# A change to a kernel

A Trainium2 kernel in raw Bass. Each change is traced through the code before it is run; then its result is given, and at the end why.

## The inputs

From the reference program:

~~~python
kernel_name = 'mk_perceiver_d2_seqx_r8_4f14db'
~~~

The reference program's inputs, by name, type and shape:

~~~text
x: float32 [1, 128, 512]
ctx_4096: float32 [1, 2048, 512]
L0_xattn_Wq: float32 [512, 4096]
L0_xattn_Wk: float32 [512, 512]
L0_xattn_Wv: float32 [512, 512]
L0_xattn_Wo: float32 [4096, 512]
L0_attn_wq_a: float32 [128, 512]
L0_attn_q_a_ln_w: float32 [128]
L0_attn_wq_b: float32 [4096, 128]
L0_attn_wkv_a: float32 [96, 512]
L0_attn_kv_a_ln_w: float32 [32]
L0_attn_wkv_b: float32 [6144, 32]
L0_attn_wo: float32 [512, 4096]
L0_ffn_gate_w: float32 [513, 3]
L0_ffn_gate_b: float32 [3]
L0_ffn_w1: float32 [3, 512, 512]
L0_ffn_b1: float32 [3, 512]
L0_ffn_w2: float32 [3, 512, 512]
L0_ffn_b2: float32 [3, 512]
L1_xattn_Wq: float32 [512, 4096]
L1_xattn_bq: float32 [4096]
L1_xattn_Wkv: float32 [512, 2048]
L1_xattn_bkv: float32 [2048]
L1_xattn_Wo: float32 [4096, 512]
L1_xattn_bo: float32 [512]
L1_attn_in_proj_w: float32 [18560, 512]
L1_attn_conv_w: float32 [10240, 1, 4]
L1_attn_conv_b: float32 [10240]
L1_attn_dt_bias: float32 [128]
L1_attn_A_log: float32 [128]
L1_attn_D: float32 [128]
L1_attn_norm_w: float32 [8192]
L1_attn_out_proj_w: float32 [512, 8192]
L1_ffn_weight: float32 [512, 512]
L1_ffn_bias: float32 [512]
L1_ffn_gate_w: float32 [8, 512]
L1_ffn_in_channel_scale: float32 [8, 512]
L1_ffn_out_channel_scale: float32 [8, 512]
~~~

## The kernel

This version passes the check below. Parts that the changes do not touch are left out, as marked.

~~~python
import math
from contextlib import ExitStack
import concourse.bass as bass
from concourse import mybir
ALU = mybir.AluOpType
ACT = mybir.ActivationFunctionType
AX = mybir.AxisListType
F32 = mybir.dt.float32
F32R = mybir.dt.float32r
P = 128
TOK = 128
D = 512
DC = D // P
CTX = 2048
NHEAD = 32
# ... lines 16 to 21 left out
class Tally:
    def __init__(self, before=()):
        self.before, self.count = dict(before), {}
    def add(self, name, by=1):
        self.count[name] = self.count.get(name, 0) + by
    def local(self, name):
        return self.count.get(name, 0)
    def at(self, name, back=0):
        return self.before.get(name, 0) + self.count.get(name, 0) - back
# ... lines 31 to 134 left out
                plan += [("PV", g, i - 1)]
                plan += [] if ahead or i <= POOL_TILES else [("COL", g, i - 1)]
            if g and 1 <= i <= 4:
                plan += [("WO", g - 1, i - 1)] if i > 2 else []
                plan += [("XADD", g - 1, i - 1)]
            plan += evictions
        if ahead:
            plan += boundary(g, h, [e for k in next_values for e in both(values(k, g))])
        else:
            plan += [("HOLD", g), ("COLS", g), ("INV", g)]
            plan += [e for j in range(4) for e in (("WO", g, j), ("XADD", g, j))]
    return plan
SIGNALS = {
    "CTX": {},
    "LATENT": {},
    "NORM": {},
    "XTURN": {},
    "XOUT": {},
    "TURNED": {},
    "COL": {},
    "WK": {"wk_hi": 1, "wk_lo": 1},
    "WV": {"wv_hi": 2, "wv_lo": 2},
    "QA": {"work": 1, "q_part": 1},
    "QB": {"q_part": 1},
    "QC": {"q_part": 1},
    "QCOL": {"q_col": 1},
    "QHI": {"q_hi": 1},
    "QLO": {"q_lo": 1},
    "K": {"work": 1, "k_full": 1},
    "KOUT": {"k_hi": 1, "k_lo": 1},
    "V": {"work": 1, "v_full": 1},
    "VOUT": {"v_out": 1},
    "S": {"s_full": 1},
    "KEEP": {"s_kept": 1},
    "MAX": {"s_max": 1},
    "TURN": {"work": 1, "m_turned": 1},
    "NEG": {"m_neg": 1},
    "ROW": {"m_row": 1},
    "SUB": {"subs": 1},
    "EXP": {"exps": 1},
    "SUM": {"sums": 1},
    "PV": {"pv": 1},
    "HOLD": {"held": 1},
    "COLS": {"e_cols": 1},
    "INV": {"e_inv": 1},
    "WO": {"work": 1, "wo_part": 1},
    "XADD": {"x_sum": 1},
}
ITEMS = {"WK": 1, "WV": 2, "QA": 4, "WO": 1}
STEPS = {
    "pe_steps": [("m_latent", 1), ("m_aT_full", 1), ("e_means", 1), ("e_logits", 1), ("e_chosen", 1),
                 ("s_dt_full", 1), ("s_cb_full", 2), ("f_logits", 1), ("f_rT_full", 1), ("f_scales", 2),
                 ("f_xT_full", 1), ("f_out_full", 1)],
    "act_steps": [("latent_hi", 1), ("m_sq", 2), ("m_aT_ready", 1), ("e_abs", 1), ("e_exp", 1), ("s_dt_abs", 1),
                  ("s_dt_exp", 1), ("s_a_exp", 1), ("s_dt_ln", 1),
                  ("f_sign_ready", 1), ("f_exp", 1), ("f_rT_ready", 1), ("f_os_ready", 1), ("f_xT_ready", 1)],
    "early_loads0": [("ctx_part1", 16), ("e_w2_in0", 16)],
    "early_loads1": [("ctx_part2", 16), ("e_w2_in1", 16)],
    "early_loads2": [("ctx_part3", 16), ("e_w2_in2", 16)],
    "dve_steps": [("latent_lo", 1), ("m_var", 1), ("m_a_ready", 1), ("m_x_sum", 1),
                  ("e_weighed", 1), ("e_ratio", 1), ("e_neg_max", 1), ("e_choice", 1), ("e_x_sum", 1),
# ... lines 196 to 202 stand in the diff
SHARED = {}
for _carrier, _signals in STEPS.items():
    _before = 0
    for _name, _times in _signals:
        SHARED[_name] = (_carrier, _before)
        _before += _times
def build(nc, a, out):
    where = [-(-nc.sbuf_base // 64) * 64]
    def place(name, shape, dt=F32, at=None):
        size = 4
        for n in shape[1:]:
            size *= n
        offset = where[0] if at is None else at
        t = nc.alloc_sbuf_tensor_at(name, shape, dt, offset=offset)
        assert offset + size <= nc.sbuf_usable_end, (name, offset + size)
        if at is None:
            where[0] = offset + -(-size // 32) * 32
        return t
    with ExitStack() as ctx:
        sems = {}
        def sem(name):
            name = SHARED.get(name, (name, 0))[0]
            if name not in sems:
                sems[name] = ctx.enter_context(nc.semaphore(name))
            return sems[name]
        def reach(name, times=1):
            return sem(name), SHARED.get(name, (name, 0))[1] + times
        banks = ctx.enter_context(nc.psum_tensor("banks", [P, 8, 512], F32))
        NORM_BANK = 7
        const = place("const", [P, C_WIDTH])
        ident = const[:, C_IDENT:C_IDENT + P]
        ones = const[:, C_ONES:C_ONES + P]
        x = place("x", [TOK, D])
        xlnT = place("xlnT", [P, DC, TOK])
        ln = place("ln", [TOK, 24])
        minus_half = place("minus_half", [TOK, 8])
        rows = place("rows", [TOK, D])
        xln = rows
        where[0] += P * 4
        shared = where[0]
        KMAX = CTX + TOK
        ctx_hi = place("ctx_hi", [P, DC, KMAX], F32R)
        ctx_lo = place("ctx_lo", [P, DC, KMAX], F32R)
        attn_base = where[0]
        values = place("values", [P, 17, 256])
        where[0] = attn_base + 2 * 17 * 256 * 4
        k_base = where[0]
        k_hi = place("k_hi", [P, KMAX], F32R)
        k_lo = place("k_lo", [P, KMAX], F32R)
        scores_base = where[0]
        scores = place("scores", [P, SLOTS, 512])
        q_base = where[0]
        q_hi = place("q_hi", [P, 512], F32R)
        q_lo = place("q_lo", [P, 512], F32R)
        heads = place("heads", [P, 4, TOK])
        pt_base = where[0]
        diag = place("diag", [P, 4, P])
        ring = place("ring", [P, RING, 512])
        bias_far = place("bias_far", [P, 2, 256])
        wk_base = where[0]
        wk_hi = place("wk_hi", [P, DC, P], F32R)
        wk_lo = place("wk_lo", [P, DC, P], F32R)
        wv_hi = place("wv_hi", [P, DC, 256], F32R)
        wv_lo = place("wv_lo", [P, DC, 256], F32R)
        norm_base = where[0]
        bias_near = place("bias_near", [P, 2, 256])
        top_base = where[0]
        top = place("top", [P, 512])
        total = place("total", [P, 512])
        stat = place("stat", [P, 8])
        bias_q = place("bias_q", [P, NHEAD])
        bias_k = place("bias_k", [P, 8])
        WO_SLOTS = 10
        where[0] = attn_base
        m_wo = place("m_wo", [P, WO_SLOTS, D])
# ... lines 278 to 286 stand in the diff
        m_w2 = place("m_w2", [P, 8, D], at=scores_base + 17408)
        m_wkbd = place("m_wkbd", [P, 16, 64], at=q_base)
        m_wabs = place("m_wabs", [P, NHEAD * 32], at=top_base)
        where[0] = pt_base
        m_q = place("m_q", [TOK, 2, 4, 96])
        m_qT = place("m_qT", [P, 2, 512])
        where[0] = wk_base - 8192
        m_p = place("m_p", [TOK, 3, 4, P])
        m_a = place("m_a", [TOK, 224])
        where[0] = wk_base
        m_wa = place("m_wa", [P, DC, 224])
        m_wvc = place("m_wvc", [P, NHEAD, 32])
        m_wkc = place("m_wkc", [P, 16, 32])
        m_lnw = place("m_lnw", [P, 2])
        m_rot = place("m_rot", [TOK, 4, 4, 32])
        m_st = place("m_st", [TOK, 3, NHEAD])
        e_w1 = place("e_w1", [P, 3, DC, D], at=k_base)
        e_w2 = place("e_w2", [P, 3, DC, D], at=attn_base)
        e_act = place("e_act", [P, 3, DC, TOK], at=attn_base + 3 * DC * D * 4 + 2048)
        e_b2 = place("e_b2", [1, 3 * D], at=q_base)
        where[0] = attn_base + 33792
        e_gw = place("e_gw", [P, DC, 4])
        e_row = place("e_row", [1, 8 + P])
        e_b1 = place("e_b1", [P, 12])
        e_s = place("e_s", [TOK, 64])
        where[0] = shared
        NSLOT = 8
        s_w = place("s_w", [P, NSLOT, DC, D])
        s_acum = place("s_acum", [P, 3, 8, P])
        s_decay = place("s_decay", [P, 2, 8, P])
        s_mix = place("s_mix", [TOK, 2, 8, P])
        s_conv = place("s_conv", [P, 2, DC, TOK])
        s_tanh = place("s_tanh", [P, 2, DC, TOK])
        s_chan = place("s_chan", [P, 2, DC, TOK])
        s_hs = place("s_hs", [TOK, 2, 512])
        s_xch = place("s_xch", [TOK, 2, 512])
        s_gate = place("s_gate", [TOK, 2, 512])
        y_base = where[0]
        s_y = place("s_y", [TOK, 2, 512])
        s_g = place("s_g", [TOK, 2, 512])
        s_gT = place("s_gT", [P, 2, DC, TOK])
        s_sq = place("s_sq", [TOK, 512])
        xT_hi = place("xT_hi", [P, DC, TOK], F32R)
        xT_lo = place("xT_lo", [P, DC, TOK], F32R)
        gate_hi = place("gate_hi", [P, DC, D], F32R)
        gate_lo = place("gate_lo", [P, DC, D], F32R)
        s_bT = place("s_bT", [P, 8, TOK])
        s_cT = place("s_cT", [P, 8, TOK])
        s_cb = place("s_cb", [TOK, 8, TOK])
        s_cw = place("s_cw", [P, 80, 4])
        s_cbias = place("s_cbias", [P, 80])
        s_dt = place("s_dt", [TOK, 9, 128])
        s_acumT = place("s_acumT", [P, TOK])
        s_row = place("s_row", [1, 3 * 128])
        s_nw = place("s_nw", [P, 64])
        s_var = place("s_var", [TOK, 4, 16])
        s_squares = s_var[:, 0, :]
        f_w = place("f_w", [P, DC, D])
        f_sign = place("f_sign", [P, DC, D])
        f_gw = place("f_gw", [P, DC, 8])
# ... lines 347 to 358 left out
            nc.vector.tensor_scalar(ln[:, 8:9], ln[:, 7:8], EPS, None, ALU.add).then_inc(sem("ln_var"), 1)
# ... lines 360 to 364 left out
        def rsqrt_pool(pool, ready, count, v, y):
            pool.wait_ge(*reach(ready, count))
            nc.gpsimd.tensor_tensor(y, v, minus_half[:, 0:v.shape[1]], ALU.pow).then_inc(sem("root_guess"), 1)
# ... lines 368 to 435 left out
        def flat(ap):
            return ap.rearrange("p h n -> p (h n)")
# ... lines 438 to 442 left out
        class Cross:
# ... lines 444 to 453 left out
            def sem(self, name):
                return sem("x_" + name)
# ... lines 456 to 459 left out
            def totals(self):
                last = []
                self.walk(lambda e, t: last.append(t))
                return last[-1].count
# ... lines 464 to 477 left out
            def sync(self, sp):
# ... lines 479 to 499 left out
                def visit(e, t):
# ... lines 501 to 509 left out
                    elif e[0] == "WO":
# ... lines 511 to 520 left out
                        if L == 0 and n == NHEAD - 1:
                            mla_second_loads(sp)
                self.walk(visit)
            def pe(self, pe):
# ... lines 525 to 535 left out
                def visit(e, t):
# ... lines 537 to 612 left out
                    elif kind == "PV":
# ... lines 614 to 621 left out
                        pe.matmul(banks[:, OUT_BANKS[g % 2], :], values[:, tile, kv * P:(kv + 1) * P],
                                  scores[:, u % SLOTS, :], start=(tile == 0), stop=(tile == self.tiles - 1)
                                  ).then_inc(self.sem("pv"), 1)
# ... lines 625 to 643 left out
            def act(self, act, early=None):
                def visit(e, t):
# ... lines 646 to 689 left out
                    elif kind == "VOUT":
                        k, g = e[1:]
                        n = min(2, self.tiles - 2 * k)
                        if self.layer == 0:
                            act.wait_ge(self.sem("v_full"), t.at("v_full"))
                            if g >= 0:
                                act.wait_ge(self.sem("pv"), self.before.get("pv", 0) + g * self.tiles + 2 * k + n)
                            nc.scalar.activation(values[:, 2 * k:2 * k + n, :].rearrange("p t n -> p (t n)"),
                                                 self.value_bank[:, 0:256 * n], ACT.Copy).then_inc(self.sem("v_out"), 1)
                    elif kind == "KEEP":
                        u = self.unit(e)
                        act.wait_ge(self.sem("s_full"), t.at("s_full"))
                        if u >= SLOTS:
                            act.wait_ge(self.sem("pv"), self.before.get("pv", 0) + u - SLOTS + 1)
# ... lines 704 to 710 left out
                    elif kind == "HOLD":
                        act.wait_ge(self.sem("pv"), t.at("pv"))
                        if e[1]:
                            act.wait_ge(self.sem("wo_part"), t.at("wo_part"))
                        nc.scalar.activation(flat(heads[:]), banks[:, OUT_BANKS[e[1] % 2], :], ACT.Copy
                                             ).then_inc(self.sem("held"), 1)
                self.walk(visit, early)
            def dve(self, dve, early=None):
                def minus(out, in0, hi):
                    return nc.vector.tensor_tensor(out, in0, hi.bitcast(F32), ALU.subtract)
                def visit(e, t):
# ... lines 722 to 781 left out
                    elif kind == "VOUT" and self.layer == 1:
# ... lines 783 to 787 left out
                        if g >= 0:
                            dve.wait_ge(self.sem("pv"), self.before.get("pv", 0) + g * self.tiles + 2 * k + n)
# ... lines 790 to 828 left out
                        g, j = e[1:]
                        dve.wait_ge(self.sem("wo_part"), self.before.get("wo_part", 0) + 4 * g + j + 1)
                        dve.wait_ge(self.sem("e_inv"), t.at("e_inv"))
                        if t.local("XADD"):
                            dve.wait_ge(self.sem("x_sum"), t.at("x_sum"))
                        nc.vector.scalar_tensor_tensor(x[:], self.x_bank[j], stat[:, 4 + j:5 + j], x[:], ALU.mult, ALU.add
                                                       ).then_inc(self.sem("x_sum"), 1)
                self.walk(visit, early)
                if not early:
                    dve.wait_ge(self.sem("x_sum"), self.before.get("x_sum", 0) + 4 * GROUPS)
            def pool(self, pool):
                def visit(e, t):
                    if e[0] == "SUM":
                        u = self.unit(e)
                        pool.wait_ge(self.sem("exps"), self.before.get("exps", 0) + u + 1)
                        s = scores[:, u % SLOTS, :]
                        if e[2] == 0:
                            if e[1]:
                                pool.wait_ge(self.sem("e_cols"), t.at("e_cols"))
                            ins = nc.gpsimd.tensor_copy(total[:], s)
                        else:
                            pool.wait_ge(self.sem("sums"), t.at("sums"))
                            ins = nc.gpsimd.tensor_tensor(total[:], total[:], s, ALU.add)
                        ins.then_inc(self.sem("sums"), 1)
                self.walk(visit)
        cross = [Cross(0)]
        cross.append(Cross(1, cross[0]))
        MLA_SCALE = P ** -0.5 * (0.1 * math.log(128.0) + 1.0) ** 2
        QUADS = NHEAD // 4
        cos = const[:, C_COS:C_COS + 32]
        sin = const[:, C_SIN:C_SIN + 32]
        PRODUCT_BANK = (4, 6)
        attended = cross[0].totals()
        def heads_of(ap):
            return ap.rearrange("p (h n) -> p h n", h=4)
        def mla_first_loads(sp):
            sp.wait_ge(cross[0].sem("s_full"), attended["s_full"])
            sp.dma_start(flat(m_wkc[:]), a["m_wkc"]).then_inc(sem("m_wkv_in"), 16)
            sp.dma_start(flat(m_wvc[:]), a["m_wvc"]).then_inc(sem("m_wkv_in"), 16)
            sp.dma_start(m_wa[:], a["m_wa"].rearrange("(c p) n -> p c n", p=P)).then_inc(sem("m_wa_in"), 16)
            sp.dma_start(m_lnw[:, 0:1], a["m_lnq"]).then_inc(sem("m_wa_in"), 16)
            for j in range(4):
                sp.dma_start(m_lnw[32 * j:32 * j + 32, 1:2], a["m_lnkv"]).then_inc(sem("m_wa_in"), 16)
        def mla_second_loads(sp):
            sp.wait_ge(cross[0].sem("pv"), attended["pv"] - cross[0].tiles + 8)
            sp.wait_ge(cross[0].sem("sums"), attended["sums"] - POOL_TILES + 8)
            sp.dma_start(flat(m_wqn[:]), a["m_wqn"]).then_inc(sem("m_wq_in"), 16)
            sp.dma_start(m_wqpe[:], a["m_wqpe"]).then_inc(sem("m_wq_in"), 16)
        def mla_sync(sp):
            sp.wait_ge(cross[0].sem("pv"), attended["pv"])
            for h in range(NHEAD):
                if h >= WO_SLOTS:
                    sp.wait_ge(*reach("m_wo_used", h - WO_SLOTS + 1))
                sp.dma_start(m_wo[:, h % WO_SLOTS, :], a["m_wo"][h * P:(h + 1) * P, :]
                             ).then_inc(sem(f"m_wo_in{h % WO_SLOTS}"), 16)
                if h == WO_SLOTS:
                    moe_small_loads(sp)
            sp.wait_ge(*reach("m_wo_used", NHEAD))
            sp.wait_ge(*reach("m_wabs_full", 2))
            for e in range(3):
# ... lines 889 to 904 stand in the diff
                                   m_wkbd[:, 8 * half + k, :], start=True, stop=True)
                mm.then_inc(sem("m_wabs_full"), 1)
            def q_up(n):
                if n == 0:
                    pe.wait_ge(*reach("m_aT_ready", 1))
                    pe.wait_ge(*reach("m_wabs", 2))
                else:
                    pe.wait_ge(*reach("m_nope", n))
                    pe.wait_ge(*reach("m_q_ready", n))
                pe.matmul(banks[:, 2, 0:256], m_aT[:, 0, :], m_wqpe[:, 256 * n:256 * (n + 1)], start=True, stop=True)
                pe.matmul(banks[:, 2, 256:384], m_aT[:, 0, :], m_wabs[:, 128 * n:128 * (n + 1)],
                          start=True, stop=True).then_inc(sem("m_q_full"), 1)
            def queries(n):
                pe.wait_ge(*reach("m_nope", n + 1))
                pe.wait_ge(*reach("m_q_ready", n + 1))
                if n:
                    pe.wait_ge(*reach("m_qT_ready", n))
                for h in range(4):
                    mm = pe.transpose(banks[0:96, 3, h * P:(h + 1) * P], m_q[:, n % 2, h, :], ident)
                mm.then_inc(sem("m_qT_full"), 1)
            def scores(n):
                pe.wait_ge(*reach("m_qT_ready", n + 1))
                if n:
                    pe.wait_ge(*reach("m_masked", n))
                for h in range(4):
                    mm = pe.matmul(banks[:, 7, h * P:(h + 1) * P], m_qT[0:96, n % 2, h * P:(h + 1) * P],
                                   m_aT[0:96, 1, :], start=True, stop=True)
                mm.then_inc(sem("m_s_full"), 1)
            def turn_probs(n):
                pe.wait_ge(*reach("m_probs", n + 1))
                if n:
                    pe.wait_ge(*reach("m_pT_ready", n))
                for h in range(4):
                    mm = pe.transpose(banks[:, 5, h * P:(h + 1) * P], m_p[:, n % 3, h, :], ident)
# ... lines 939 to 961 stand in the diff
            mm.then_inc(sem("xln_turned"), 1)
            products(1)
            pe.wait_ge(*reach("xlnT_ready", 2))
            pe.wait_ge(*reach("m_wa_in", 96))
            for c in range(DC):
# ... lines 967 to 979 stand in the diff
                if n < QUADS:
# ... lines 981 to 996 stand in the diff
                nc.scalar.activation(m_wabs[:, 512 * half:512 * (half + 1)], banks[:, 2 + half, :],
                                     ACT.Copy).then_inc(sem("m_wabs"), 1)
            def product(q):
                act.wait_ge(*reach("m_wo_used", 4 * q + 4))
                nc.scalar.activation(m_w2[:, q, :], banks[:, PRODUCT_BANK[q % 2], :], ACT.Copy,
                                     scale=m_lnw[:, 1:2]).then_inc(sem("m_w2_ready"), 1)
            def nope(n):
                act.wait_ge(*reach("m_q_full", n + 1))
                if n >= 2:
                    act.wait_ge(*reach("m_qT_full", n - 1))
                nc.scalar.activation(m_q[:, n % 2, :, 64:96], heads_of(banks[:, 2, 256:384]),
# ... lines 1008 to 1031 stand in the diff
                    if n >= 2:
                        act.wait_ge(*reach("m_s_full", n - 1))
                    nc.scalar.activation(m_qT[0:96, n % 2, :], banks[0:96, 3, :],
                                         ACT.Copy).then_inc(sem("m_qT_ready"), 1)
                if n + 1 < QUADS:
                    nope(n + 1)
# ... lines 1038 to 1044 stand in the diff
                    act.wait_ge(*reach("m_neg_max", n + 1))
                    for h in range(4):
# ... lines 1047 to 1054 stand in the diff
                ins = nc.vector.tensor_tensor(t[k], v, per_head(w, heads, 32), ALU.mult)
            ins.then_inc(sem("m_turned"), 1)
            dve.wait_ge(*reach("m_turned", count + 1))
            nc.vector.tensor_tensor(first, t[0], t[1], ALU.subtract)
            return nc.vector.tensor_tensor(second, t[2], t[3], ALU.add)
        def mla_dve(dve):
            dve.wait_ge(*reach("m_sq", 2))
            nc.vector.tensor_scalar(ln[:, 14:15], ln[:, 12:13], 1.0 / 128, RMS_EPS, ALU.mult, ALU.add)
            nc.vector.tensor_scalar(ln[:, 15:16], ln[:, 13:14], 1.0 / 32, RMS_EPS, ALU.mult,
                                    ALU.add).then_inc(sem("m_var"), 1)
            dve.wait_ge(*reach("m_var", 1))
            rsqrt_dve(dve, ln[:, 14:16], ln[:, 16:18], ln[:, 18:20])
            nc.vector.tensor_scalar(m_a[:, 0:P], banks[:, 0, 0:P], ln[:, 16:17], None, ALU.mult)
            nc.vector.tensor_scalar(m_a[:, 192:224], banks[:, 0, P:P + 32], ln[:, 17:18], None, ALU.mult)
            rotate(dve, banks[:, 0, 160:224:2].unsqueeze(1), banks[:, 0, 161:224:2].unsqueeze(1),
                   m_a[:, 128:160].unsqueeze(1), m_a[:, 160:192].unsqueeze(1), 1, 0).then_inc(sem("m_a_ready"), 1)
            dve.wait_ge(*reach("m_a_ready", 1))
            def turn_queries(n):
                dve.wait_ge(*reach("m_nope", n + 1))
                if n:
                    dve.wait_ge(*reach("m_q_ready", n))
                pe_part = heads_of(banks[:, 2, 0:256])
                rotate(dve, pe_part[:, :, 0:64:2], pe_part[:, :, 1:64:2], m_q[:, n % 2, :, 0:32],
                       m_q[:, n % 2, :, 32:64], 4, n + 1).then_inc(sem("m_q_ready"), 1)
            turn_queries(0)
            for n in range(QUADS + 1):
                if n:
                    h = 4 * (n - 1)
                    dve.wait_ge(*reach("m_exps", 4 * n))
                    nc.vector.reciprocal(m_st[:, 2, h:h + 4], m_st[:, 1, h:h + 4]).then_inc(sem("m_inv"), 1)
                    dve.wait_ge(*reach("m_inv", n))
                    nc.vector.tensor_tensor(m_p[:, (n - 1) % 3], m_p[:, (n - 1) % 3],
                                            per_column(m_st[:, 2, h:h + 4], 4, P),
                                            ALU.mult).then_inc(sem("m_probs"), 1)
                if n + 1 < QUADS:
                    turn_queries(n + 1)
                if n < QUADS:
                    dve.wait_ge(*reach("m_s_full", n + 1))
                    if n >= 3:
                        dve.wait_ge(*reach("m_pT_full", n - 2))
                    nc.vector.scalar_tensor_tensor(
                        m_p[:, n % 3], heads_of(banks[:, 7, :]), MLA_SCALE,
                        per_head(const[:, C_CAUSAL:C_CAUSAL + P], 4, P), ALU.mult, ALU.add).then_inc(sem("m_masked"), 1)
                    dve.wait_ge(*reach("m_masked", n + 1))
                    nc.vector.tensor_reduce(m_st[:, 0, 4 * n:4 * n + 4], m_p[:, n % 3], AX.X, ALU.max,
                                            negate=True).then_inc(sem("m_neg_max"), 1)
            dve.wait_ge(*reach("m_out_part", QUADS))
            nc.vector.tensor_tensor(x[:], x[:], banks[:, 1, :], ALU.add).then_inc(sem("m_x_sum"), 1)
            dve.wait_ge(*reach("m_x_sum", 1))
# ... lines 1104 to 1126 stand in the diff
            sp.wait_ge(cross[0].sem("x_sum"), attended["x_sum"])
            sp.dma_start(e_gw[:, :, 0:3], a["e_gw"][0:D, :].rearrange("(c p) n -> p c n", p=P)
                         ).then_inc(sem("e_small_in"), 16)
            sp.dma_start(e_row[0:1, 0:3], a["e_gw"][D:D + 1, :]).then_inc(sem("e_small_in"), 16)
            sp.dma_start(e_row[0:1, 4:7], a["e_gb"]).then_inc(sem("e_small_in"), 16)
            sp.dma_start(e_b1[:], a["e_b1"]).then_inc(sem("e_small_in"), 16)
        def moe_sync(sp):
            def second(e):
                sp.dma_start(e_w2[:, e], a["e_w2"][e].rearrange("(c p) n -> p c n", p=P)).then_inc(sem(f"e_w2_in{e}"), 16)
            second(0)
# ... lines 1137 to 1143 stand in the diff
            for e in range(3):
                pe.wait_ge(sem(f"e_w1_in{e}"), 16)
                for f in range(DC):
                    for c in range(DC):
                        mm = pe.matmul(banks[:, 3 + e, f * P:(f + 1) * P], e_w1[:, e, c, f * P:(f + 1) * P],
                                       xlnT[:, c, :], start=(c == 0), stop=(c == 3))
                mm.then_inc(sem("e_pre"), 1)
                if e == 0:
                    pe.wait_ge(*reach("e_weighed", 1))
                    pe.matmul(banks[:, 0, 0:2], ones, e_s[:, 2:4], start=True, stop=True).then_inc(sem("e_means"), 1)
            pe.wait_ge(*reach("e_small_in", 64))
            for c in range(DC):
                pe.matmul(banks[:, 1, 0:3], xlnT[:, c, :], e_gw[:, c, 0:3], start=(c == 0), stop=False)
            pe.matmul(banks[:, 1, 0:3], ones[0:1, :], e_row[0:1, 4:7], start=False, stop=False)
            pe.wait_ge(*reach("e_ratio", 1))
            pe.matmul(banks[:, 1, 0:3], ratio_row, e_row[0:1, 0:3], start=False, stop=True).then_inc(sem("e_logits"), 1)
            for e in range(3):
                pe.wait_ge(*reach("e_hidden", 4 * (e + 1)))
                pe.wait_ge(*reach(f"e_w2_in{e}", 16))
                bank = (6, 7, 3)[e]
                for f in range(DC):
                    pe.matmul(banks[:, bank, :], e_act[:, e, f, :], e_w2[:, e, f, :], start=(f == 0), stop=False)
                if e == 0:
                    pe.wait_ge(*reach("e_b2_in", 16))
                pe.matmul(banks[:, bank, :], ones[0:1, :], e_b2[0:1, e * D:(e + 1) * D],
                          start=False, stop=True).then_inc(sem("e_out"), 1)
                if e == 0:
                    pe.wait_ge(*reach("e_choice", 1))
                    pe.matmul(banks[:, 2, 0:6], ones[0:1, :], e_s[0:1, 40:46], start=True,
                              stop=True).then_inc(sem("e_chosen"), 1)
        def moe_act(act):
            act.wait_ge(*reach("xln_ready", 3))
            nc.scalar.activation(e_act[:, 0].rearrange("p c n -> p (c n)"), xln[:], ACT.Abs,
                                 accum_out=e_s[:, 0:1]).then_inc(sem("e_abs"), 1)
            ln_act(act, 2)
            act.wait_ge(*reach("e_small_in", 64))
            act.wait_ge(*reach("e_abs", 1))
            def hidden(e):
                act.wait_ge(*reach("e_pre", e + 1))
                for f in range(DC):
                    nc.scalar.activation(e_act[:, e, f, :], banks[:, 3 + e, f * P:(f + 1) * P], EXPERT[e],
                                         bias=e_b1[:, 4 * e + f:4 * e + f + 1]).then_inc(sem("e_hidden"), 1)
            hidden(0)
            cross[1].act(act, early=True)
            act.wait_ge(*reach("e_neg_max", 1))
            nc.scalar.activation(e_s[:, 8:11], banks[:, 1, 0:3], ACT.Exp, bias=e_s[:, 5:6],
                                 accum_out=e_s[:, 6:7]).then_inc(sem("e_exp"), 1)
            hidden(1)
            hidden(2)
        def moe_dve(dve):
            def then(ins):
                own_steps[0] += 1
                ins.then_inc(sem("dve_own"), 1)
                dve.wait_ge(*reach("dve_own", own_steps[0]))
            def tt(o, i0, i1, op):
                return nc.vector.tensor_tensor(e_s[:, o:o + 1], e_s[:, i0:i0 + 1], e_s[:, i1:i1 + 1], op)
            dve.wait_ge(*reach("e_abs", 1))
            nc.vector.tensor_scalar(e_s[:, 2:4], const[:, C_MEANS:C_MEANS + 2], e_s[:, 0:1], None,
                                    ALU.mult).then_inc(sem("e_weighed"), 1)
            dve.wait_ge(*reach("e_means", 1))
            then(nc.vector.tensor_scalar(e_s[:, 4:5], banks[:, 0, 1:2], 1e-8, None, ALU.add))
# ... lines 1205 to 1207 left out
            cross[1].dve(dve, early=True)
# ... lines 1209 to 1265 left out
        def ssm_sync(sp):
            sp.wait_ge(cross[1].sem("x_sum"), 8 * GROUPS)
# ... lines 1268 to 1680 left out
            for c in range(DC):
                mm = pe.transpose(banks[:, 4, c * P:(c + 1) * P], f_xs[:, c * P:(c + 1) * P], ident)
            mm.then_inc(sem("f_xT_full"), 1)
            pe.wait_ge(*reach("f_xT_ready", 1))
            for c in range(DC):
                mm = pe.matmul(banks[:, 5, :], f_xT[:, c, :], f_sign[:, c, :], start=(c == 0), stop=(c == 3))
            mm.then_inc(sem("f_out_full"), 1)
        def ffn_act(act):
            act.wait_ge(*reach("f_neg_max", 1))
            nc.scalar.activation(f_r[:, 0:8], banks[:, 0, 0:8], ACT.Exp, bias=f_r[:, 16:17],
                                 accum_out=f_r[:, 17:18]).then_inc(sem("f_exp"), 1)
            act.wait_ge(*reach("f_rT_full", 1))
            nc.scalar.activation(f_rT[:], banks[0:8, 1, 0:P], ACT.Copy).then_inc(sem("f_rT_ready"), 1)
            act.wait_ge(*reach("f_scales", 2))
            nc.scalar.activation(f_os[:], banks[:, 3, :], ACT.Copy).then_inc(sem("f_os_ready"), 1)
            act.wait_ge(*reach("f_xT_full", 1))
            act.wait_ge(*reach("f_sign_ready", 1))
            nc.scalar.activation(f_xT[:].rearrange("p c n -> p (c n)"), banks[:, 4, :],
                                 ACT.Copy).then_inc(sem("f_xT_ready"), 1)
        def ffn_dve(dve):
            dve.wait_ge(*reach("f_logits", 1))
            nc.vector.tensor_reduce(f_r[:, 16:17], banks[:, 0, 0:8], AX.X, ALU.max, negate=True
                                    ).then_inc(sem("f_neg_max"), 1)
            dve.wait_ge(*reach("f_exp", 1))
            nc.vector.reciprocal(f_r[:, 18:19], f_r[:, 17:18]).then_inc(sem("f_inv"), 1)
            dve.wait_ge(*reach("f_inv", 1))
            nc.vector.tensor_scalar(f_r[:, 8:16], f_r[:, 0:8], f_r[:, 18:19], None, ALU.mult
                                    ).then_inc(sem("f_routing"), 1)
            dve.wait_ge(*reach("f_scales", 1))
            nc.vector.tensor_tensor(f_xs[:], xln[:], banks[:, 2, :], ALU.mult).then_inc(sem("f_scaled"), 1)
            dve.wait_ge(*reach("f_bias_in", 16))
            nc.vector.tensor_tensor(x[:], x[:], f_bias[:], ALU.add).then_inc(sem("f_biased"), 1)
            dve.wait_ge(*reach("f_out_full", 1))
            dve.wait_ge(*reach("f_os_ready", 1))
            dve.wait_ge(*reach("f_biased", 1))
            nc.vector.tensor_tensor(f_os[:], f_os[:], banks[:, 5, :], ALU.mult).then_inc(sem("f_y"), 1)
            dve.wait_ge(*reach("f_y", 1))
            nc.vector.tensor_tensor(x[:], x[:], f_os[:], ALU.add).then_inc(sem("f_x_sum"), 1)
        block = ctx.enter_context(nc.Block())
        @block.sync
        def _(sp):
            sp.dma_start(x[:], a["x"]).then_inc(sem("x_in"), 16)
            cross[0].sync(sp)
            mla_sync(sp)
            moe_sync(sp)
            sp.dma_start(bias_q[:], a["bq1"]).then_inc(sem("biases_in"), 16)
            sp.dma_start(bias_k[:], a["bkv1"][:, 0:8]).then_inc(sem("biases_in"), 16)
            for n, rows_of in enumerate((bias_near, bias_far)):
                sp.dma_start(rows_of[:], a["bv1"][:, 2 * n:2 * n + 2, :].broadcast_to([P, 2, 256])
                             ).then_inc(sem("biases_in"), 16)
            cross[1].sync(sp)
            ssm_sync(sp)
            sp.wait_ge(*reach("f_x_sum", 1))
            sp.dma_start(out, x[:]).then_inc(sem("out_written"), 16)
            sp.wait_ge(*reach("out_written", 16))
        @block.gpsimd
        def _(pool):
            nc.gpsimd.memset(minus_half[:], -0.5).then_inc(sem("half_set"), 1)
            pool.wait_ge(*reach("half_set", 1))
            ln_pool(pool, 0)
            cross[0].pool(pool)
# ... lines 1742 to 1748 stand in the diff
            ln_pool(pool, 4)
            ssm_pool(pool)
            ln_pool(pool, 5)
        @block.tensor
        def _(pe):
            cross[0].pe(pe)
            mla_pe(pe)
            ln_pe(pe, 2)
            moe_pe(pe)
            cross[1].pe(pe)
            ln_pe(pe, 4)
            ssm_pe(pe)
            ln_pe(pe, 5)
            ffn_pe(pe)
        @block.scalar
        def _(act):
            cross[0].act(act)
            mla_act(act)
            moe_act(act)
            act.wait_ge(*reach("biases_in", 64))
            cross[1].act(act, early=False)
            ln_act(act, 4)
            ssm_act(act)
            ln_act(act, 5)
            ffn_act(act)
        @block.vector
        def _(dve):
            cross[0].dve(dve)
            ln_dve(dve, 1)
            mla_dve(dve)
            ln_dve(dve, 2)
            moe_dve(dve)
            ln_dve(dve, 3)
            dve.wait_ge(*reach("biases_in", 64))
            cross[1].dve(dve, early=False)
            ln_dve(dve, 4)
            ssm_dve(dve)
            ln_dve(dve, 5)
            ffn_dve(dve)
_OUT = (1, 128, 512)
def kernel(**inputs):
    import numpy as np
    import concourse.bacc as bacc
    from concourse.bass_utils import run_bass_kernel_spmd
    t, arrays = _layout(np, inputs)
    nc = bacc.Bacc("TRN2", target_bir_lowering=False, num_devices=1)
    aps = {n: nc.dram_tensor(n, v.shape, mybir.dt.from_np(v.dtype), kind="ExternalInput").ap()
           for n, v in arrays.items()}
    out = nc.dram_tensor("y", (128, 512), mybir.dt.float32, kind="ExternalOutput").ap()
    build(nc, aps, out)
    r = run_bass_kernel_spmd(nc, [arrays], core_ids=[0])
    return r.results[0]["y"].reshape(_OUT)
def _layout(np, i):
    c = np.ascontiguousarray
    i = {k: np.asarray(v) for k, v in i.items()}
    ar = {
        "x": c(i["x"][0]),
        "ctxT": c(i["ctx_4096"][0].T),
        "const": _constants(np),
        "Wq0": i["L0_xattn_Wq"], "Wk0": i["L0_xattn_Wk"], "Wv0": i["L0_xattn_Wv"], "Wo0": i["L0_xattn_Wo"],
        "Wq1": i["L1_xattn_Wq"], "Wk1": c(i["L1_xattn_Wkv"][:, :1024]), "Wv1": c(i["L1_xattn_Wkv"][:, 1024:]),
# ... lines 1810 to 1816 left out
        "m_wvc": c(i["L0_attn_wkv_b"].reshape(32, 192, 32)[:, 64:].transpose(1, 0, 2).reshape(128, 1024)),
        "m_wo": c(i["L0_attn_wo"].T),
# ... lines 1819 to 1832 left out
def _constants(np):
# ... lines 1834 to 1845 left out
    return np.concatenate([
        (k == m), np.ones((128, 128)), (k <= m), (k > m), np.where(m <= k, 0.0, MASKED),
# ... lines 1848 to 1850 left out
~~~

## The check

Each version is built for the chip and then run in the instruction-level simulator with its race detector on. The run must end, and the outputs must be finite and agree with the reference within bounds. A version can fail by a data race, a semaphore race, a deadlock, NaN or inf, wrong values, a read of memory that it has not written, or a refusal by the build. The simulator fills memory that was never written with NaN and refuses most reads of bytes that still belong to an earlier tile.

## Change 1, to the kernel above

~~~diff
--- before.py
+++ after.py
@@ -196,7 +196,7 @@
                   ("bq_scaled", 1), ("bo_added", 1), ("s_dt_u", 1), ("s_cb_ready", 2),
                   ("f_neg_max", 1), ("f_inv", 1), ("f_routing", 1),
                   ("f_scaled", 1), ("f_biased", 1), ("f_y", 1), ("f_x_sum", 1)],
-    "pool_steps": [("m_cleared", 2), ("m_spread", 6), ("m_cpad_clear", 1), ("m_cpad_ready", 4)],
+    "pool_steps": [("m_cleared", 1), ("m_spread", 2)],
 }
 for _k in range(8):
     STEPS[f"slot_loads{_k}"] = [(f"m_wo_in{_k}", 64 if _k < 2 else 48), (f"s_w_in{_k}", 0)]
@@ -278,9 +278,8 @@
         m_pT = place("m_pT", [P, 2, 512])
         where[0] += 2048
         m_aT = place("m_aT", [P, 2, TOK])
-        m_cpad = place("m_cpad", [TOK, 4, P])
+        where[0] += 2048
         m_u = place("m_u", [P, 8, TOK])
-        m_wvpad = place("m_wvpad", [P, NHEAD, P], at=k_base)
         where[0] = scores_base
         m_wqn = place("m_wqn", [P, 16, P])
         m_wqpe = place("m_wqpe", [P, NHEAD * 64])
@@ -889,16 +888,14 @@
                 sp.dma_start(e_w1[:, e], a["e_w1"][e].rearrange("(c p) n -> p c n", p=P)
                              ).then_inc(sem(f"e_w1_in{e}"), 16)
         def mla_pe(pe):
-            done = [0]
-            def products(count):
-                for h in range(done[0], done[0] + count):
-                    q = h // 4
-                    if h % 4 == 0 and q >= 2:
-                        pe.wait_ge(*reach("m_w2_ready", q - 1))
+            def products(q):
+                if q >= 2:
+                    pe.wait_ge(*reach("m_w2_ready", q - 1))
+                for j in range(4):
+                    h = 4 * q + j
                     pe.wait_ge(sem(f"m_wo_in{h % WO_SLOTS}"), 16 * (h // WO_SLOTS + 1))
-                    pe.matmul(banks[:, PRODUCT_BANK[q % 2], :], m_wvpad[:, h, :], m_wo[:, h % WO_SLOTS, :],
-                              start=(h % 4 == 0), stop=(h % 4 == 3)).then_inc(sem("m_wo_used"), 1)
-                done[0] += count
+                    pe.matmul(banks[32 * j:32 * j + 32, PRODUCT_BANK[q % 2], :], m_wvc[:, h, :], m_wo[:, h % WO_SLOTS, :],
+                              start=True, stop=True).then_inc(sem("m_wo_used"), 1)
             def absorbed(half):
                 for k in range(8):
                     mm = pe.matmul(banks[:, 2 + half, 64 * k:64 * (k + 1)], m_wqn[:, 8 * half + k, :],
@@ -939,23 +936,21 @@
                 mm.then_inc(sem("m_pT_full"), 1)
             def latents(n):
                 pe.wait_ge(*reach("m_pT_ready", n + 1))
-                if n == 0:
-                    pe.wait_ge(*reach("m_cpad_ready", 4))
-                else:
+                if n:
                     pe.wait_ge(*reach("m_u_ready", n))
                 for j in range(4):
-                    mm = pe.matmul(banks[:, 0, 0:P], m_cpad[:, j, :], m_pT[:, n % 2, j * P:(j + 1) * P],
-                                   start=(j == 0), stop=(j == 3))
-                mm.then_inc(sem("m_u_full"), 1)
+                    pe.matmul(banks[32 * j:32 * j + 32, 0, 0:P], m_a[:, 192:224], m_pT[:, n % 2, j * P:(j + 1) * P],
+                              start=True, stop=True).then_inc(sem("m_u_full"), 1)
             def project(n):
                 pe.wait_ge(*reach("m_u_ready", n + 1))
                 pe.wait_ge(*reach("m_w2_ready", n + 1))
                 pe.matmul(banks[:, 1, :], m_u[:, n, :], m_w2[:, n, :], start=(n == 0),
                           stop=(n == QUADS - 1)).then_inc(sem("m_out_part"), 1)
             pe.wait_ge(*reach("m_wq_in", 32))
-            pe.wait_ge(*reach("m_spread", 6))
+            pe.wait_ge(*reach("m_spread", 2))
             absorbed(0)
-            products(1)
+            pe.wait_ge(*reach("m_wkv_in", 32))
+            products(0)
             pe.wait_ge(*reach("xln_ready", 2))
             for c in range(DC):
                 mm = pe.transpose(banks[:, NORM_BANK, c * P:(c + 1) * P], xln[:, c * P:(c + 1) * P], ident)
@@ -967,13 +962,12 @@
                 mm = pe.matmul(banks[:, 0, 0:224], xlnT[:, c, :], m_wa[:, c, :], start=(c == 0), stop=(c == 3))
             mm.then_inc(sem("m_latent"), 1)
             absorbed(1)
+            products(2)
             products(3)
             pe.wait_ge(*reach("m_a_ready", 1))
             pe.transpose(banks[:, 1, 0:P], m_a[:, 0:P], ident)
             pe.transpose(banks[0:96, 1, P:2 * P], m_a[:, P:224], ident).then_inc(sem("m_aT_full"), 1)
-            products(1)
             q_up(0)
-            products(2)
             for n in range(QUADS + 2):
                 if n >= 2:
                     latents(n - 2)
@@ -981,16 +975,14 @@
                     queries(n)
                 if n + 1 < QUADS:
                     q_up(n + 1)
-                if n < QUADS - 2:
-                    products(2)
                 if n < QUADS:
                     scores(n)
                 if n >= 2:
                     project(n - 2)
                 if 0 <= n - 1 < QUADS:
                     turn_probs(n - 1)
-                if n < QUADS - 2:
-                    products(2)
+                if n < QUADS - 4:
+                    products(n + 4)
         def mla_act(act):
             def absorbed(half):
                 act.wait_ge(*reach("m_wabs_full", half + 1))
@@ -1008,24 +1000,26 @@
                                      ACT.Copy).then_inc(sem("m_nope"), 1)
             absorbed(0)
             ln_act(act, 1)
+            act.wait_ge(*reach("m_wa_in", 96))
+            product(0)
+            product(1)
             act.wait_ge(*reach("m_latent", 1))
             nc.scalar.activation(m_rot[:, 0], banks[:, 0, 0:P], ACT.Square,
                                  accum_out=ln[:, 12:13]).then_inc(sem("m_sq"), 1)
             nc.scalar.activation(m_rot[:, 1, 0, :], banks[:, 0, P:P + 32], ACT.Square,
                                  accum_out=ln[:, 13:14]).then_inc(sem("m_sq"), 1)
             absorbed(1)
+            product(2)
+            product(3)
             act.wait_ge(*reach("m_aT_full", 1))
-            act.wait_ge(*reach("m_wa_in", 96))
             nc.scalar.activation(m_aT[:, 0, :], banks[:, 1, 0:P], ACT.Copy, scale=m_lnw[:, 0:1])
             nc.scalar.activation(m_aT[0:64, 1, :], banks[0:64, 1, P:2 * P], ACT.Copy)
             nc.scalar.activation(m_aT[64:96, 1, :], banks[64:96, 1, P:2 * P], ACT.Copy,
                                  scale=m_lnw[64:96, 1:2]).then_inc(sem("m_aT_ready"), 1)
-            product(0)
             nope(0)
-            product(1)
             for n in range(QUADS + 2):
                 if n >= 2:
-                    act.wait_ge(*reach("m_u_full", n - 1))
+                    act.wait_ge(*reach("m_u_full", 4 * (n - 1)))
                     nc.scalar.activation(m_u[:, n - 2, :], banks[:, 0, 0:P], ACT.Copy).then_inc(sem("m_u_ready"), 1)
                 if n < QUADS:
                     act.wait_ge(*reach("m_qT_full", n + 1))
@@ -1038,7 +1032,7 @@
                 if 0 <= n - 1 < QUADS:
                     act.wait_ge(*reach("m_pT_full", n))
                     if n >= 3:
-                        act.wait_ge(*reach("m_u_full", n - 2))
+                        act.wait_ge(*reach("m_u_full", 4 * (n - 2)))
                     nc.scalar.activation(m_pT[:, (n - 1) % 2, :], banks[:, 5, :],
                                          ACT.Copy).then_inc(sem("m_pT_ready"), 1)
                 if n < QUADS:
@@ -1047,8 +1041,8 @@
                         nc.scalar.activation(m_p[:, n % 3, h, :], m_p[:, n % 3, h, :], ACT.Exp,
                                              bias=m_st[:, 0, 4 * n + h:4 * n + h + 1],
                                              accum_out=m_st[:, 1, 4 * n + h:4 * n + h + 1]).then_inc(sem("m_exps"), 1)
-                if n < QUADS - 2:
-                    product(n + 2)
+                if n < QUADS - 4:
+                    product(n + 4)
         def rotate(dve, even, odd, first, second, heads, count):
             t = [m_rot[:, k, 0:heads, :] for k in range(4)]
             for k, (v, w) in enumerate(((even, cos), (odd, sin), (odd, cos), (even, sin))):
@@ -1104,23 +1098,12 @@
         def mla_pool_weights(pool):
             pool.wait_ge(cross[0].sem("s_full"), attended["s_full"])
             nc.gpsimd.memset(flat(m_wkbd[:]), 0.0).then_inc(sem("m_cleared"), 1)
-            nc.gpsimd.memset(flat(m_wvpad[:]), 0.0).then_inc(sem("m_cleared"), 1)
-            pool.wait_ge(*reach("m_cleared", 2))
+            pool.wait_ge(*reach("m_cleared", 1))
             pool.wait_ge(*reach("m_wkv_in", 32))
             for half in range(2):
                 k = slice(64 * half, 64 * half + 64)
                 nc.gpsimd.tensor_copy(m_wkbd[k, :, 32 * half:32 * half + 32], m_wkc[k, :, :]).then_inc(sem("m_spread"), 1)
             pool.wait_ge(*reach("m_spread", 2))
-            for j in range(4):
-                nc.gpsimd.tensor_copy(m_wvpad[:, j:NHEAD:4, 32 * j:32 * j + 32],
-                                      m_wvc[:, j:NHEAD:4, :]).then_inc(sem("m_spread"), 1)
-            pool.wait_ge(cross[0].sem("pv"), attended["pv"])
-            nc.gpsimd.memset(flat(m_cpad[:]), 0.0).then_inc(sem("m_cpad_clear"), 1)
-        def mla_pool(pool):
-            pool.wait_ge(*reach("m_a_ready", 1))
-            pool.wait_ge(*reach("m_cpad_clear", 1))
-            for j in range(4):
-                nc.gpsimd.tensor_copy(m_cpad[:, j, 32 * j:32 * j + 32], m_a[:, 192:224]).then_inc(sem("m_cpad_ready"), 1)
         EXPERT = (ACT.Tanh, ACT.Gelu, ACT.Silu)
         ratio_row = e_row[0:1, 8:8 + P]
         def moe_small_loads(sp):
@@ -1137,7 +1120,7 @@
             second(1)
             sp.wait_ge(*reach("m_s_full", QUADS))
             sp.dma_start(e_b2[:], a["e_b2"]).then_inc(sem("e_b2_in"), 16)
-            sp.wait_ge(*reach("m_u_full", QUADS))
+            sp.wait_ge(*reach("m_u_full", 4 * QUADS))
             second(2)
             sp.wait_ge(*reach("m_x_sum", 1))
         def moe_pe(pe):
@@ -1742,7 +1725,6 @@
             mla_pool_weights(pool)
             ln_pool(pool, 1)
             rsqrt_pool(pool, "m_var", 1, ln[:, 14:16], ln[:, 16:18])
-            mla_pool(pool)
             ln_pool(pool, 2)
             ln_pool(pool, 3)
             cross[1].pool(pool)
~~~

### Trace

1. The diff, hunk by hunk.
   - `pool_steps` shrinks to `("m_cleared", 1), ("m_spread", 2)`.
   - `m_cpad` becomes a 2048-byte gap, and `m_wvpad` at `k_base` goes.
   - `products(q)` issues four 32-partition matmuls from `m_wvc` into bank 4 or 6.
   - `latents(n)` issues four 32-partition matmuls from `m_a[:, 192:224]` into bank 0, each incrementing `m_u_full`.
   - The PE prologue waits for `m_spread` 2 and `m_wkv_in` 32, and the products move earlier.
   - Products 4 to 7 run in trips 0 to 3.
   - On Activation, `product(0)` to `product(3)` move before `m_aT_full`, the `m_wa_in` wait moves up, and `m_u_full` thresholds become multiples of 4.
   - Pool loses the padding work and `mla_pool`.
   - `moe_sync` waits for `4 * QUADS`.

2. Shared Pool semaphore. `m_cleared` has base 0 and one increment. `m_spread` has base 1, and the two copies bring the carrier to 3. `reach("m_spread", 2)` is 3. The copies are issued only after `reach("m_cleared", 1)`, so value 1 comes only from the memset. Every printed user of the `m_cpad` names goes with the hunk, so the counts agree.

3. Layout. From `attn_base`: `m_wo` 20480, `m_pT` 4096, gap 2048, `m_aT` 1024, new gap 2048, `m_u` 4096, total 33792. That is exactly where `e_gw` starts, so no tensor moves.

4. Operands of `products`. The stationary operand is `m_wvc[:, h, :]`, [128, 32]. The moving operand is [128, 512] fp32 and the output is 32 partitions by 512, one full bank. Start partitions are 0, 32, 64 and 96, which the Trainium skill, under TensorE, lists as the legal column tiles. Does `start=True` four times in one bank clear a neighbour? The PSUM page of the Trainium skill limits the cleared region on trn2 to the bank times the quadrants written. Each matmul owns one quadrant and each group is a single matmul, so nothing is lost. The old zero-padded sum put head j's 32 rows on partitions 32j to 32j+31, and so does this.

5. Who writes `m_wvc` before PE reads it? `mla_first_loads` issues two DMAs on `m_wkv_in`, total 32, and PE now runs `pe.wait_ge(*reach("m_wkv_in", 32))` before `products(0)`. Does anything overwrite it before head 31? It occupies `wk_base` + 3584 to 7680, between `m_wa` and `m_wkc`. The next printed claimants are the layer 1 weights, loaded after `moe_sync`, whose last wait is `m_x_sum`. That sum follows `m_out_part` 8, and PE is past head 31 by then. The region holds.

6. Banks 4 and 6 at the start. Bank 4 was already written at this point by head 0. Bank 6 is now written by `products(1)` right after the norm transposes, formerly only after `absorbed(1)`. Could a cross-attention read of bank 6 still be open? PE has passed `xln_ready` 2, the norm of the `x` produced by the final XADD. XADD waits for `wo_part` and `e_inv`, and the final WO consumes the held heads. The old readers are behind that chain.

7. Earlier writes of `m_w2`. `product(0)` now writes at `scores_base + 17408` before `absorbed(1)` reads `m_wqn` and `m_wkbd`. `m_wqn` ends at +8192 and `m_wqpe` at +16384, both below. Does `m_wkbd` at `q_base` overlap `m_w2`, which ends at +33792? `SLOTS` is left out, yet the printed code bounds it. `e_b2`, 6144 bytes at `q_base`, is loaded after `m_s_full` 8, while `project` still reads slots 5 to 7 of `m_w2`, so in the passing version `e_b2` is disjoint from those slots. Either `q_base` is at least +33792 or it is at most +21504. A `q_base` below +16384 would place `m_wkbd` over `m_wqn` or `m_wqpe`, all live together in `absorbed` and `q_up`. Hence `m_wkbd` is likely above `m_w2`. Old score readers: the SUMs feed the column sums that XADD needs, and Activation writes only after `ln_act(act, 1)` and `m_wo_used` 4.

8. The scale operand. `product(0)` reads `m_lnw[:, 1:2]`. The loads total 16 × 6 = 96 and `m_wa_in` 96 is now waited just before it. The later reads in the `m_aT` copies follow on the same queue, so moving the wait loses nothing.

9. Prologue progress. `products(0)` reaches `m_wo_used` 4. PE transposes and issues `products(1)`, reaching 8, before it waits for `xlnT_ready`. Activation can finish `ln_act`, `product(0)` and `product(1)`. PE then does the latent, `absorbed(1)`, `products(2)` with `m_w2_ready` 1 and `products(3)` with 2. Head 10's load needs `m_wo_used` 1 and head 15's needs 6. Activation does the squares, `absorbed(1)`, `product(2)` at 12 and `product(3)` at 16, then `m_aT_full`. No wait points backwards.

10. Loop progress. Trip 0: `products(4)` needs `m_w2_ready` 3, already supplied. Activation's `product(4)` needs `m_wo_used` 20, issued after `scores(0)`. Trip 1: `products(5)` needs 4. Trip 2: `products(6)` needs 5, from `product(4)` at the end of Activation's trip 0. Trip 3: `products(7)` needs 6, from trip 1; `product(7)` needs 32. `project(7)` needs 8. `q` and `q - 2` share a bank, and the `q - 1` threshold means `product(q - 2)` has read it. A cycle does not form.

11. `latents`. `m_a[:, 192:224]` is written by VectorE before `m_a_ready`, which PE waits for before its transposes. Removing `m_cpad_ready` therefore leaves no unwritten read. Is `m_a` kept until latent 7? It starts at `wk_base - 2048`, the place of `bias_far`, whose load follows the `m_x_sum` wait. Bank 0 before `latents(0)`: its readers finished before `m_a_ready`, the squares through `m_sq`. Later trips wait for `m_u_ready` n.

12. Counts of `m_u_full`. Trip 2 waits for 4, trip 9 for 32. `m_pT` reuse at trip 3 waits for 4, when latent 0 is complete, and at trip 8 for 24, latents 0 to 5, with slot 7 % 2 = 1 last read by latent 5. `second(2)`, which overwrites `m_pT`, waits for 32. The TensorE page states that matmuls complete in program order, tiles included, so 4n means all four quadrants.

13. Expert loads. `m_wo_used` 32 now arrives at trip 3 instead of trip 5. `e_w1` covers `k_base` to `scores_base` + 7168: the former keys and part of `m_wqn`. `m_wabs_full` 2 is also waited, and `m_wvpad` no longer lives there. `e_w2` parts 0 and 1 cover `m_wo` slots 0 to 7, all consumed. The earlier timing meets no live reader.

14. Pool's removed `pv` wait. It guarded only the `m_cpad` memset. The remaining `m_wkbd` memset overlays `q_hi` and `q_lo` and follows `s_full`; the next Pool work has its own waits.

15. No fault was found. The riskiest access is the early `m_w2` write beside the live `m_wkbd`, likely closed by the layout argument in step 7; next is the direct read of `m_wvc`, closed by the `m_wkv_in` wait. The forecast is that the version passes.

Verdict before the run: it passes the check (chance of passing: 90 in 100).

### Result

The version passed the check. It also gave the right result on a Trainium2 chip.

## Why change 1 passed

A near version failed with a data race:

~~~text
RaceCondition: Serialization hazard (Pool instruction with Q7 core 0 reading SBUF partitions 64-79 then Pool instruction with Q7 core 4 reading SBUF partitions 64-79): the earlier instruction is Pool instruction #140 and engine Pool is only synchronized with Pool instructions through #138 when the current instruction issues; two Q7 cores both reading, or both writing, the same 16 SBUF partitions at the same time can corrupt data and hang the Pool engine (seen on trn2 hardware). Make the Pool engine wait for the earlier instruction's completion before it issues the current one.
Earlier instruction:
[cut]
~~~

From that version to this one:

~~~diff
--- before.py
+++ after.py
@@ -1104,4 +1104,5 @@
                 k = slice(64 * half, 64 * half + 64)
                 nc.gpsimd.tensor_copy(m_wkbd[k, :, 32 * half:32 * half + 32], m_wkc[k, :, :]).then_inc(sem("m_spread"), 1)
+            pool.wait_ge(*reach("m_spread", 2))
         EXPERT = (ACT.Tanh, ACT.Gelu, ACT.Silu)
         ratio_row = e_row[0:1, 8:8 + P]
~~~

The place most easily broken is the tail of `mla_pool_weights`. The `half` 1 copy, `nc.gpsimd.tensor_copy(m_wkbd[k, :, ...], m_wkc[k, :, :])`, starts at partition 64, so its Q7 core 0 serves partitions 64-79. A following Pool instruction that starts at partition 0 serves those same partitions with core 4. Two cores may then read them at once.

Before the change, `pool.wait_ge(*reach("m_spread", 2))` stood ahead of the `m_wvpad` copies. Change 1 deletes those copies but keeps the wait, which now stands before `ln_pool(pool, 1)`. `m_spread` has base 1 on `pool_steps`, so the wait is for 3: one memset and two copies. It can pass only when both copies are complete.

The near version differs only by lacking that line. Its message names Q7 core 0 then core 4, both reading partitions 64-79, with Pool synchronized only through #138 while the earlier instruction is #140. The earlier one is likely the second copy. The later one is likely the next Pool arithmetic, reached through `ln_pool`, whose body is left out.

The rule on two cores reading the same 16 partitions comes from the message. The GPSIMD page of the Trainium skill adds that consecutive Pool instructions are no barrier between cores. PE's own `m_spread` wait does not hold Pool back.

The trace in hindsight. The forecast was right, but no step reached the line that the near version shows to be decisive. Step 2 counted the carrier to 3 correctly, yet did not look at the retained Pool wait after the copies or at core placement.

Step 14 closes with "the next Pool work has its own waits", which does not settle the matter: the near version has those waits and still races, because they do not cover the second copy. What protects the passing version is `pool.wait_ge(*reach("m_spread", 2))`.

Steps 4 and 9 to 12 closed the column tiles, the prologue, the loop and the `m_u_full` counts soundly; the numbers recount. Step 7 leaned on the left-out `SLOTS` and on the old version's pass; the clean run agrees with its layout. Step 6 relied partly on left-out readers of bank 6, and the run reports no conflict there.

To carry over. When Pool instructions are removed after a copy that starts at partition 64, check that Pool still waits for that copy before its next instruction starting at partition 0, since different Q7 cores then serve the same partitions.
